# A change to a kernel

A Trainium2 kernel in Tile for eight cores. Each change is traced through the code before it is run; then its result is given, and at the end why.

## The inputs

From the reference program:

~~~python
kernel_name = 'mk_macaron_d1_jaxref_r8_f08bbd'
~~~

The reference program's inputs, by name, type and shape, before any split over the cores:

~~~text
L0_attn_x: bfloat16 [16, 256, 256]
L0_attn_Wq: bfloat16 [2048, 256]
L0_attn_Wk: bfloat16 [512, 256]
L0_attn_Wv: bfloat16 [512, 256]
L0_attn_Wo: bfloat16 [256, 2048]
L0_attn_qn_w: bfloat16 [128]
L0_attn_kn_w: bfloat16 [128]
L0_ffn_gate_w: bfloat16 [256, 768]
L0_ffn_up_w: bfloat16 [256, 768]
L0_ffn_down_w: bfloat16 [768, 256]
L0_ffn_gate_scale: bfloat16 [768]
L0_ffn_up_scale: bfloat16 [768]
L0_ffn_down_scale: bfloat16 [256]
~~~

## The kernel

This version passes the check below.

~~~python
import numpy as np
import ml_dtypes
import concourse.bass as bass
import concourse.tile as tile
from concourse import mybir
BF = mybir.dt.bfloat16
F32 = mybir.dt.float32
ALU = mybir.AluOpType
ACT = mybir.ActivationFunctionType
PSUM = bass.MemoryType.PSUM
D = 256
T = 256
HD = 128
NH = 16
NKV = 4
I = 768
NIT = I // 128
LN_EPS = 1e-5
RMS_EPS = 1e-6
def input_shard_spec():
    return {"L0_attn_x": (("core_a", "core_b", "hbm"), None, None)}
def _tables():
    inv = 1.0 / 10000.0 ** (np.arange(0, HD, 2, dtype=np.float32) / HD)
    fr = np.arange(T, dtype=np.float32)[:, None] * inv[None, :]
    emb = np.concatenate([fr, fr], axis=-1)
    sgn = np.where(np.arange(HD) < 64, -1.0, 1.0).astype(np.float32)
    cs = np.stack([np.cos(emb).T, sgn[:, None] * np.sin(emb).T], axis=1)
    ident = np.eye(HD, dtype=np.float32)
    p = np.arange(128)[:, None]
    q = np.arange(64)[None, :]
    m = ((p >= q) & (p <= q + 64)).astype(np.float32)
    m0 = (p <= q).astype(np.float32)
    mask = np.stack([m0, m, m, m], axis=1)
    neg = np.ascontiguousarray((mask.transpose(2, 1, 0) - 1.0) * 1e30)
    b = ml_dtypes.bfloat16
    return (cs.astype(np.float32), ident.astype(b), mask.astype(b), neg.astype(b))
def kernel(tc, ins, outs):
    nc = tc.nc
    V, S, G, PE, SP = nc.vector, nc.scalar, nc.gpsimd, nc.tensor, nc.sync
    x, Wq, Wk, Wv, Wo = (ins["L0_attn_" + n] for n in ("x", "Wq", "Wk", "Wv", "Wo"))
    out = outs[0]
    csn, cmn, mkn, ngn = _tables()
    cs_d = nc.inline_tensor(csn, name="cs_tab")
    cm_d = nc.inline_tensor(cmn, name="cm_tab")
    mk_d = nc.inline_tensor(mkn, name="mk_tab")
    ng_d = nc.inline_tensor(ngn, name="ng_tab")
    from contextlib import ExitStack
    es = ExitStack()
    with es:
        cp = es.enter_context(tc.tile_pool(name="const", bufs=1))
        wp = es.enter_context(tc.tile_pool(name="wts", bufs=1))
        tp = es.enter_context(tc.tile_pool(name="tmp", bufs=2))
        pp = es.enter_context(tc.tile_pool(name="ps", bufs=5, space=PSUM))
        ET = mybir.EngineType
        es.enter_context(tc.manual_schedule(engines={ET.PE, ET.Activation, ET.DVE, ET.Pool, ET.SP}))
        def mm_bank(shape, dt=F32):
            return pp.tile(shape, dt, name="mm")
        xt = cp.tile([128, 4, D], BF, name="xt")
        xsrc = x.rearrange("b (t p) d -> b p t d", p=128)
        cm = cp.tile([128, 128], BF, name="cm")
        ident = cm[:]
        gu = wp.tile([128, 2, 2, 2, 384], BF, name="gu", tag="rx2")
        gsrc = ins["L0_ffn_gate_w"].rearrange("(k p) (f i) -> f p k i", p=128, f=2)
        usrc = ins["L0_ffn_up_w"].rearrange("(k p) (f i) -> f p k i", p=128, f=2)
        dw = wp.tile([128, NIT, D], BF, name="dw")
        wqn = wp.tile([128, 24, D], BF, name="wqn", tag="rx0")
        won = wp.tile([128, 2, NH * HD], BF, name="won", tag="rx1")
        wqs = Wq.rearrange("(t p) d -> p t d", p=128)
        SP.dma_start(out=xt[:, 0:2], in_=xsrc[0])
        S.dma_start(out=cm[:], in_=cm_d[:])
        SP.dma_start(out=gu[:, 0, 0], in_=gsrc[0])
        S.dma_start(out=gu[:, 0, 1], in_=usrc[0])
        SP.dma_start(out=xt[:, 2:4], in_=xsrc[1])
        S.dma_start(out=gu[:, 1, 0], in_=gsrc[1])
        SP.dma_start(out=gu[:, 1, 1], in_=usrc[1])
        S.dma_start(out=wqn[:, 16:20], in_=Wk.rearrange("(t p) d -> p t d", p=128))
        SP.dma_start(out=dw[:], in_=ins["L0_ffn_down_w"].rearrange("(t p) d -> p t d", p=128))
        S.dma_start(out=wqn[:, 20:24], in_=Wv.rearrange("(t p) d -> p t d", p=128))
        for i in range(4):
            (SP if i % 2 else S).dma_start(out=wqn[:, 4 * i:4 * i + 4], in_=wqs[:, 4 * i:4 * i + 4])
        sml = cp.tile([128, 15], BF, name="sml")
        dsb = cp.tile([128, D], BF, name="dsb")
        cs = cp.tile([128, 2, T], F32, name="cs")
        mask = cp.tile([128, 4, 64], BF, name="mask")
        SP.dma_start(out=dsb[:], in_=ins["L0_ffn_down_scale"][:].partition_broadcast(128))
        SP.dma_start(out=cs[:], in_=cs_d[:])
        knw = ins["L0_attn_kn_w"].rearrange("(p o) -> p o", o=1)
        with nc.allow_non_contiguous_dma(reason="small"):
            G.dma_start(out=sml[:, 0:6], in_=ins["L0_ffn_gate_scale"].rearrange("(t p) -> p t", p=128))
            G.dma_start(out=sml[:, 6:12], in_=ins["L0_ffn_up_scale"].rearrange("(t p) -> p t", p=128))
            G.dma_start(out=sml[:, 12:13], in_=ins["L0_attn_qn_w"].rearrange("(p o) -> p o", o=1))
            G.dma_start(out=sml[:, 13:14], in_=knw)
            SP.dma_start(out=sml[0:64, 14:15], in_=knw[64:128])
            SP.dma_start(out=sml[64:128, 14:15], in_=knw[0:64])
        for t in range(2):
            SP.dma_start(out=won[:, t], in_=Wo.rearrange("(t p) d -> t p d", p=128)[t])
        SP.dma_start(out=mask[:], in_=mk_d[:])
        mhalf = cp.tile([128, 4], F32, name="mhalf")
        G.memset(mhalf[:], -0.5)
        eps_rms = cp.tile([128, 1], F32, name="eps_rms")
        V.memset(eps_rms[:], RMS_EPS)
        ones = cp.tile([128, 32], BF, name="ones")
        V.memset(ones[:], 1.0)
        def copy(eng, dst, src):
            if eng is S:
                S.copy(dst, src)
            else:
                eng.tensor_copy(out=dst, in_=src)
        class LN:
            def __init__(self, src, tts, dstT, off):
                self.src, self.tts, self.dstT, self.off = src, tts, dstT, off
                n = len(tts)
                self.mv = tp.tile([128, n, 2], F32, name="mv", bufs=8)
                self.ve = tp.tile([128, n], F32, name="ve", bufs=8)
                self.rs = tp.tile([128, n], F32, name="rs", bufs=8)
            def stats(self, j):
                st = tp.tile([128, 6], F32, name="st", bufs=4)
                V.bn_stats(out=st[:], in_=self.src[:, self.tts[j]])
                V.bn_aggr(out=self.mv[:, j], in_=st[:])
            def rstd(self):
                V.tensor_scalar(out=self.ve[:], in0=self.mv[:, :, 1], scalar1=LN_EPS, scalar2=None, op0=ALU.add)
                G.tensor_tensor(out=self.rs[:], in0=self.ve[:], in1=mhalf[:, 0:len(self.tts)], op=ALU.pow)
            def norm(self, again=False):
                if not again:
                    self.xn = [tp.tile([128, D], BF, name="xn", bufs=6) for _ in self.tts]
                for tt, j, xn in zip(self.tts, range(2), self.xn):
                    V.tensor_scalar(out=xn[:], in0=self.src[:, tt], scalar1=self.mv[:, j, 0:1], scalar2=self.rs[:, j:j + 1], op0=ALU.subtract, op1=ALU.mult)
            def transpose(self, eng):
                self.transpose_mm()
                self.transpose_copy(eng)
            def transpose_mm(self):
                n = len(self.tts)
                self.ps = ps = mm_bank([128, 2, n, 128], BF)
                for j in range(n):
                    for k in range(2):
                        PE.transpose(ps[:, k, j], self.xn[j][:, k * 128:(k + 1) * 128], ident)
            def transpose_copy(self, eng):
                n = len(self.tts)
                copy(eng, self.dstT[:, :, self.off:self.off + 128 * n].rearrange("p k (j t) -> p k j t", j=n), self.ps[:])
        U16 = mybir.dt.uint16
        def quant_c(src, n):
            e = tp.tile([128, n], BF, name="qe", tag="m", bufs=3)
            V.tensor_scalar(out=e[:].bitcast(U16), in0=src.bitcast(U16), scalar1=0x7F80, scalar2=None, op0=ALU.bitwise_and)
            c = tp.tile([128, n], BF, name="qc", tag="m", bufs=3)
            V.tensor_scalar(out=c[:], in0=e[:], scalar1=2.0 ** -6, scalar2=24.0, op0=ALU.max, op1=ALU.mult)
            return c
        guq = wp.tile([128, 2, 2, 2, 384], BF, name="guq")
        gu_ct = [None, None]
        def quant_gu_c(f):
            gu_ct[f] = quant_c(gu[:, f].rearrange("p i k c -> p (i k c)"), 1536)
        def quant_gu(f):
            src = gu[:, f].rearrange("p i k c -> p (i k c)")
            dst = guq[:, f].rearrange("p i k c -> p (i k c)")
            c = gu_ct[f]
            t = tp.tile([128, 1536], BF, name="qt", bufs=2)
            V.tensor_tensor(out=t[:], in0=src, in1=c[:], op=ALU.add)
            G.tensor_tensor(out=dst[:, 768:], in0=t[:, 768:], in1=c[:, 768:], op=ALU.subtract)
            V.tensor_tensor(out=dst[:, 0:768], in0=t[:, 0:768], in1=c[:, 0:768], op=ALU.subtract)
        wqT = wp.tile([128, 2, 24, 128], BF, name="wqT")
        def transpose_w(t4, eng):
            ps = mm_bank([128, 2, 4, 128], BF)
            for k in range(2):
                for i in range(4):
                    PE.transpose(ps[:, k, i], wqn[:, t4 * 4 + i, k * 128:(k + 1) * 128], ident)
            copy(eng, wqT[:, :, t4 * 4:t4 * 4 + 4], ps[:])
        woT = wp.tile([128, NH, D], BF, name="woT")
        def transpose_wo(h4, eng):
            ps = mm_bank([128, 4, 2, 128], BF)
            for hh in range(4):
                for t in range(2):
                    PE.transpose(ps[:, hh, t], won[:, t, (4 * h4 + hh) * 128:(4 * h4 + hh + 1) * 128], ident)
            copy(eng, woT[:, 4 * h4:4 * h4 + 4], ps[:].rearrange("p h t c -> p h (t c)"))
        class FFN:
            def __init__(self, srcT, res, dst):
                self.srcT, self.res, self.dst = srcT, res, dst
                self.fT = tp.tile([128, NIT, T], BF, name="fT")
                self.po = [None, None]
            def gate_up(self, it, j=None):
                n, lo = (T, 0) if j is None else (128, 128 * j)
                ps = mm_bank([128, 2, n])
                for i in range(2):
                    for k in range(2):
                        PE.matmul(ps[:, i], guq[:, it // 3, i, k, (it % 3) * 128:(it % 3 + 1) * 128], self.srcT[:, k, lo:lo + n], start=k == 0, stop=k == 1)
                sg = tp.tile([128, n], BF, name="sg%d" % n, bufs=4)
                S.activation(out=sg[:], in_=ps[:, 0], func=ACT.Silu, scale=gs[:, it:it + 1])
                V.scalar_tensor_tensor(out=self.fT[:, it, lo:lo + n], in0=ps[:, 1], scalar=us[:, it:it + 1], in1=sg[:], op0=ALU.mult, op1=ALU.mult)
            def down(self, j):
                self.down_mm(j)
                self.down_add(j)
            def down_mm(self, j):
                self.po[j] = po = pp.tile([128, D], F32, name="o", bufs=3)
                for it in range(NIT):
                    PE.matmul(po[:], self.fT[:, it, j * 128:(j + 1) * 128], dwq[:, it], start=it == 0, stop=it == NIT - 1)
            def down_add(self, j):
                V.tensor_tensor(out=self.dst[j], in0=self.po[j][:], in1=self.res[:, j], op=ALU.add)
        xnT1 = cp.tile([128, 2, 512], BF, name="xnT1")
        l0 = LN(xt, (0, 1), xnT1, 0)
        l1 = LN(xt, (2, 3), xnT1, 256)
        S.preload_act_table_set("silu_and_others")
        smf = cp.tile([128, 12], F32, name="smf")
        gs = smf[:, 0:6]
        us = smf[:, 6:12]
        dq0 = wp.tile([128, NIT * D], BF, name="dq0", tag="rx3")
        dsh = cp.tile([128, D], BF, name="dsh")
        dwq = wp.tile([128, NIT, D], BF, name="dwq")
        dwf = dw[:].rearrange("p a d -> p (a d)")
        dct = []
        def quant_down():
            dc = dct[0]
            dt = tp.tile([128, NIT * D], BF, name="qt", bufs=2)
            for eng, c in ((G, slice(768, 1536)), (V, slice(0, 768))):
                eng.tensor_tensor(out=dt[:, c], in0=dwf[:, c], in1=dc[:, c], op=ALU.add)
                eng.tensor_tensor(out=dq0[:, c], in0=dt[:, c], in1=dc[:, c], op=ALU.subtract)
        def scale_down(h):
            if h == 0:
                V.tensor_scalar(out=dsh[:], in0=dsb[:], scalar1=0.5, scalar2=None, op0=ALU.mult)
            V.tensor_tensor(out=dwq[:, 3 * h:3 * h + 3], in0=dq0[:, 768 * h:768 * h + 768].rearrange("p (a d) -> p a d", d=D),
                            in1=dsh[:].unsqueeze(1).to_broadcast([128, 3, D]), op=ALU.mult)
        x1 = cp.tile([128, 4, D], F32, name="x1")
        x2 = cp.tile([128, 4, D], F32, name="x2")
        f0 = FFN(xnT1[:, :, 0:256], xt[:, 0:2], [x1[:, j] for j in (0, 1)])
        f1 = FFN(xnT1[:, :, 256:512], xt[:, 2:4], [x1[:, j] for j in (2, 3)])
        xTs, khs, vts, cTs = [], [], [], []
        KEY0 = (0, 0, 64, 128)
        VT = (0, 0, 1, 2)
        for b in range(2):
            khs.append(cp.tile([128, 2, 4, T], BF, name="kh%d" % b))
            xTs.append(cp.tile([128, 2, T], BF, name="xT%d" % b))
            vts.append(cp.tile([128, 3, 512], BF, name="vt%d" % b))
            cTs.append(cp.tile([128, NH, T], BF, name="cT%d" % b))
        w1 = cp.tile([128, 3], F32, name="w1")
        tabs = cp.tile([128, 2, 2, T], BF, name="tabs")
        l2 = [LN(x1, (2 * b, 2 * b + 1), xTs[b], 0) for b in range(2)]
        def rope_tables():
            V.tensor_scalar(out=w1[:, 0:1], in0=sml[:, 12:13], scalar1=1.0, scalar2=None, op0=ALU.add)
            V.tensor_scalar(out=w1[:, 1:3], in0=sml[:, 13:15], scalar1=1.0, scalar2=HD ** -0.5, op0=ALU.add, op1=ALU.mult)
            G.tensor_scalar(out=tabs[:, 1, 0], in0=cs[:, 0], scalar1=w1[:, 1:2], scalar2=None, op0=ALU.mult)
            G.tensor_scalar(out=tabs[:, 1, 1], in0=cs[:, 1], scalar1=w1[:, 2:3], scalar2=None, op0=ALU.mult)
            G.tensor_scalar(out=tabs[:, 0, 0], in0=cs[:, 0], scalar1=w1[:, 0:1], scalar2=None, op0=ALU.mult)
            G.tensor_scalar(out=tabs[:, 0, 1], in0=cs[:, 1], scalar1=w1[:, 0:1], scalar2=-1.0, op0=ALU.mult, op1=ALU.mult)
        dp = es.enter_context(tc.tile_pool(name="dram", bufs=12, space=bass.MemoryType.DRAM))
        def to_dram(r, n):
            d = dp.tile([4, n], BF, name="rd")
            SP.dma_start(out=d[:], in_=r[0:128:32])
            return d
        def from_dram(dst, d):
            SP.dma_start(out=dst, in_=d[:].rearrange("h t -> (h t)").partition_broadcast(128))
        FAST_B = ()
        FAST_E = ()
        sel = cp.tile([128, 4, 128], BF, name="sel")
        G.memset(sel[:], 0.0)
        for h in range(4):
            G.memset(sel[32 * h:32 * h + 32, h], 1.0 / 32)
        def pe_broadcast(r, n):
            out = []
            for h2 in range(2):
                ps = mm_bank([128, 2, n])
                for hh in range(2):
                    PE.matmul(ps[:, hh], sel[:, 2 * h2 + hh], r[:], start=True, stop=True)
                out.append(ps)
            return out
        esum = cp.tile([128, 8, 2], F32, name="esum")
        rsum = cp.tile([128, 8], F32, name="rsum")
        tiny = cp.tile([128, 1], F32, name="tiny")
        G.memset(tiny[:], 2.0 ** -62)
        flag = cp.tile([1, 1], mybir.dt.int32, name="flag")
        class Bundle:
            def __init__(self, b, g):
                self.b, self.g = b, g
                self.i = 5 * b + (0 if g is None else g + 1)
                self.wcols = 16 if g is None else 4 * g
                self.fast_b = self.i in FAST_B
            def A(self, engs=(S, S)):
                xT = xTs[self.b]
                if self.g is None:
                    self.k2 = wp.tile([128, 2, 4, T], BF, name="k2%d" % self.b, tag="rx%d" % (2 + self.b))
                    qb = self.k2[:, 0]
                else:
                    qb = tp.tile([128, 4, T], BF, name="qb", bufs=6)[:]
                self.qb = qb
                for h2 in range(2):
                    ps = mm_bank([128, 2, T])
                    for hh in range(2):
                        for k in range(2):
                            PE.matmul(ps[:, hh], wqT[:, k, self.wcols + 2 * h2 + hh], xT[:, k, 0:T], start=k == 0, stop=k == 1)
                    copy(engs[h2], qb[:, 2 * h2:2 * h2 + 2], ps[:])
            def square(self, engs=(V, V)):
                self.sq = sq = tp.tile([128, 4, T], BF, name="sq", bufs=4)
                for h2 in range(2):
                    h = slice(2 * h2, 2 * h2 + 2)
                    engs[h2].tensor_tensor(out=sq[:, h], in0=self.qb[:, h], in1=self.qb[:, h], op=ALU.mult)
            def B(self):
                ss = pp.tile([128, T], F32, name="o", bufs=3)
                for h in range(4):
                    PE.matmul(ss[32 * h:32 * h + 32], ones[:], self.sq[:, h], start=True, stop=True, tile_position=(0, 32 * h))
                ln = tp.tile([128, T], F32, name="ln", bufs=2)
                self.r = r = tp.tile([128, T], BF, name="r", bufs=8)
                S.activation(out=ln[:], in_=ss[:], func=ACT.Ln, scale=1.0 / HD, bias=eps_rms[:])
                S.activation(out=r[:], in_=ln[:], func=ACT.Exp, scale=-0.5)
                if not self.fast_b:
                    self.rd = to_dram(r, T)
            def H(self):
                if self.fast_b:
                    self.rb = pe_broadcast(self.r, T)
                else:
                    self.rb = tp.tile([128, 4, T], BF, name="rb", bufs=5)
                    from_dram(self.rb[:].rearrange("p h t -> p (h t)"), self.rd)
            def swap_raw(self):
                for a, b in ((0, 64), (64, 0)):
                    SP.dma_start(out=self.k2[a:a + 64, 1], in_=self.k2[b:b + 64, 0])
            def CK(self):
                m = tp.tile([128, 2, 4, T], BF, name="m", tag="m", bufs=3)
                V.tensor_tensor(out=m[:], in0=self.k2[:], in1=tabs[:, 1].unsqueeze(2).to_broadcast([128, 2, 4, T]), op=ALU.mult)
                V.tensor_tensor(out=m[:, 0], in0=m[:, 0], in1=m[:, 1], op=ALU.add)
                for h2 in range(2) if self.fast_b else (slice(0, 4),):
                    h = slice(2 * h2, 2 * h2 + 2) if self.fast_b else h2
                    V.tensor_tensor(out=khs[self.b][:, 0, h], in0=m[:, 0, h], in1=self.rb[h2][:] if self.fast_b else self.rb[:], op=ALU.mult)
            def C(self):
                if self.g is None:
                    return self.CK()
                qb = self.qb
                if self.fast_b:
                    for h2 in range(2):
                        V.tensor_tensor(out=qb[:, 2 * h2:2 * h2 + 2], in0=qb[:, 2 * h2:2 * h2 + 2], in1=self.rb[h2][:], op=ALU.mult)
                else:
                    V.tensor_tensor(out=qb, in0=qb, in1=self.rb[:], op=ALU.mult)
                self.m = m = tp.tile([128, 2, 4, T], BF, name="m", tag="m", bufs=3)
                V.tensor_tensor(out=m[:], in0=qb.unsqueeze(1).to_broadcast([128, 2, 4, T]),
                                in1=tabs[:, 0].unsqueeze(2).to_broadcast([128, 2, 4, T]), op=ALU.mult)
            def K(self):
                kh = khs[self.b]
                for a, b in ((0, 64), (64, 0)):
                    SP.dma_start(out=kh[a:a + 64, 1], in_=kh[b:b + 64, 0])
            def D(self):
                g, mq, kh = self.g, self.m, khs[self.b]
                self.pt = pt = tp.tile([128, 4, 4, 64], BF, name="pt", bufs=6)
                for j2 in range(2):
                    ps = mm_bank([128, 2, 4, 64])
                    for jj in range(2):
                        j = 2 * j2 + jj
                        for i in range(2):
                            PE.matmul(ps[:, jj], kh[:, i, g, KEY0[j]:KEY0[j] + 128], mq[:, i, :, 64 * j:64 * j + 64], start=i == 0, stop=i == 1)
                    S.activation(out=pt[:, 2 * j2:2 * j2 + 2], in_=ps[:], func=ACT.Exp,
                                 accum_out=esum[:, 4 * self.b + g, j2:j2 + 1])
            def M(self, engs):
                for j2 in range(2):
                    p = self.pt[:, 2 * j2:2 * j2 + 2]
                    engs[j2].tensor_tensor(out=p, in0=p, in1=mask[:, 2 * j2:2 * j2 + 2].unsqueeze(2).to_broadcast([128, 2, 4, 64]), op=ALU.mult)
            def E(self):
                pl = pp.tile([128, 256], F32, name="o", bufs=3)
                for j in range(4):
                    PE.matmul(pl[32 * j:32 * j + 32], ones[:], self.pt[:, j].rearrange("p h q -> p (h q)"), start=True, stop=True, tile_position=(0, 32 * j))
                ll = tp.tile([128, 256], F32, name="ln", bufs=2)
                S.activation(out=ll[:], in_=pl[:], func=ACT.Ln, bias=tiny[:])
                self.rl = rl = tp.tile([128, 256], BF, name="r", bufs=8)
                k = 4 * self.b + self.g
                S.activation(out=rl[:], in_=ll[:], func=ACT.Exp, scale=-1.0, accum_out=rsum[:, k:k + 1])
                if self.i not in FAST_E:
                    self.rld = to_dram(rl, 256)
            def G(self):
                self.rlb = rlb = tp.tile([128, 4, 256], BF, name="rlb", bufs=5)
                if self.i in FAST_E:
                    for j2, ps in enumerate(pe_broadcast(self.rl, 256)):
                        copy(S, rlb[:, 2 * j2:2 * j2 + 2], ps[:])
                else:
                    from_dram(rlb[:].rearrange("p h t -> p (h t)"), self.rld)
            def F(self, j2):
                g = self.g
                ps = mm_bank([128, 2, 4, 64])
                for jj in range(2):
                    j = 2 * j2 + jj
                    PE.matmul(ps[:, jj], vts[self.b][:, VT[j], g * 128:(g + 1) * 128], self.pt[:, j], start=True, stop=True)
                V.tensor_tensor(out=cTs[self.b][:, 4 * g:4 * g + 4, 128 * j2:128 * j2 + 128].rearrange("p h (j q) -> p j h q", j=2),
                                in0=ps[:], in1=self.rlb[:, 2 * j2:2 * j2 + 2].rearrange("p j (h q) -> p j h q", h=4), op=ALU.mult)
        def check_sums(dst):
            V.tensor_scalar(out=esum[:], in0=esum[:], scalar1=2.0 ** 60, scalar2=None, op0=ALU.is_le)
            V.tensor_tensor(out=esum[:, :, 0], in0=esum[:, :, 0], in1=esum[:, :, 1], op=ALU.mult)
            V.scalar_tensor_tensor(out=dst, in0=rsum[:], scalar=2.0 ** 38, in1=esum[:, :, 0], op0=ALU.is_le, op1=ALU.mult)
        def raise_flag(ok):
            ps = pp.tile([32, 8, 8], F32, name="o", bufs=3)
            PE.matmul(ps[:], ones[:], ok, start=True, stop=True)
            cnt = tp.tile([1, 1], F32, name="cnt", bufs=1)
            V.tensor_reduce(out=cnt[:], in_=ps[0:1].rearrange("p a b -> p (a b)"), axis=mybir.AxisListType.X, op=ALU.min)
            V.tensor_scalar(out=flag[:], in0=cnt[:], scalar1=127.5, scalar2=None, op0=ALU.is_lt)
        def robust_attention(b):
            neg = tp.tile([64, 4, 128], BF, name="neg", bufs=1)
            SP.dma_start(out=neg[:], in_=ng_d[:])
            for g in range(4):
                u = Bundle(b, g)
                u.fast_b = True
                for st in "A square B H C".split():
                    getattr(u, st)()
                pt = tp.tile([128, 4, 4, 64], BF, name="pt", bufs=6)
                for h in range(4):
                    ps = mm_bank([64, 4, 128])
                    for j in range(4):
                        for i in range(2):
                            PE.matmul(ps[:, j], u.m[:, i, h, 64 * j:64 * j + 64], khs[b][:, i, g, KEY0[j]:KEY0[j] + 128], start=i == 0, stop=i == 1)
                    sm = tp.tile([64, 4, 128], F32, name="sm", tag="qt", bufs=2)
                    V.tensor_tensor(out=sm[:], in0=ps[:], in1=neg[:], op=ALU.add)
                    mx = tp.tile([64, 4], F32, name="mx")
                    V.tensor_reduce(out=mx[:], in_=sm[:], axis=mybir.AxisListType.X, op=ALU.max)
                    V.tensor_tensor(out=sm[:], in0=sm[:], in1=mx[:].unsqueeze(2).to_broadcast([64, 4, 128]), op=ALU.subtract)
                    S.activation(out=sm[:], in_=sm[:], func=ACT.Exp)
                    sl = tp.tile([64, 4], F32, name="sl")
                    V.tensor_reduce(out=sl[:], in_=sm[:], axis=mybir.AxisListType.X, op=ALU.add)
                    V.reciprocal(out=sl[:], in_=sl[:])
                    pb = tp.tile([64, 4, 128], BF, name="pb", tag="rb", bufs=5)
                    V.tensor_tensor(out=pb[:], in0=sm[:], in1=sl[:].unsqueeze(2).to_broadcast([64, 4, 128]), op=ALU.mult)
                    pT = mm_bank([128, 4, 64], BF)
                    for j in range(4):
                        PE.transpose(pT[:, j], pb[:, j], cm[0:64, 0:64])
                    S.copy(pt[:, :, h], pT[:])
                for j2 in range(2):
                    ps = mm_bank([128, 2, 4, 64])
                    for jj in range(2):
                        j = 2 * j2 + jj
                        PE.matmul(ps[:, jj], vts[b][:, VT[j], g * 128:(g + 1) * 128], pt[:, j], start=True, stop=True)
                    S.copy(cTs[b][:, 4 * g:4 * g + 4, 128 * j2:128 * j2 + 128].rearrange("p h (j q) -> p j h q", j=2), ps[:])
            for j in range(2):
                wo(b, j)
        def values(b, engs):
            for j in range(2):
                ps = mm_bank([128, 512])
                for k in range(2):
                    PE.matmul(ps[:], xTs[b][:, k, 128 * j:128 * j + 128], wqT[:, k, 20:24].rearrange("p a c -> p (a c)"), start=k == 0, stop=k == 1)
                copy(engs[j], vts[b][:, 2 * j], ps[:])
        def values_mid(b):
            vt = vts[b]
            SP.dma_start(out=vt[0:64, 1], in_=vt[64:128, 0])
            SP.dma_start(out=vt[64:128, 1], in_=vt[0:64, 2])
        wops = {}
        def wo_mm(b, j, g):
            tt = 2 * b + j
            if g == 0:
                wops[tt] = pp.tile([128, D], F32, name="o", bufs=3)
            for h in range(4 * g, 4 * g + 4):
                PE.matmul(wops[tt][:], cTs[b][:, h, j * 128:(j + 1) * 128], woT[:, h], start=h == 0, stop=h == NH - 1)
        def wo_add(b, j):
            tt = 2 * b + j
            V.tensor_tensor(out=x2[:, tt], in0=wops[tt][:], in1=x1[:, tt], op=ALU.add)
        def wo(b, j):
            for g in range(4):
                wo_mm(b, j, g)
            wo_add(b, j)
        us_ = [Bundle(b, g) for b in range(2) for g in (None, 0, 1, 2, 3)]
        xnT3 = [cp.tile([128, 2, T], BF, name="xnT3%d" % b) for b in range(2)]
        l3 = [LN(x2, (tt,), xnT3[tt // 2], tt % 2 * 128) for tt in range(4)]
        NOK = (0, 0, 8, 0)
        xo = [cp.tile([128, D + NOK[i]], BF, name="xo%d" % i) for i in range(4)]
        g0 = FFN(xnT3[0], x2[:, 0:2], [xo[j][:, 0:D] for j in (0, 1)])
        g1 = FFN(xnT3[1], x2[:, 2:4], [xo[j][:, 0:D] for j in (2, 3)])
        osrc = out.rearrange("(r b) (t p) d -> b t p r d", b=2, p=128)
        def gather(cc, i):
            cc.remote_dma_broadcast_einops(every[i][:], xo[i][:], remote_sem=cc.sems[i], repeat="R p f -> S p R f")
        def store(cc, i):
            cc.wait_inc(cc.sems[i], 16, acquire=[every[i][:]])
            SP.dma_start(out=osrc[i // 2, i % 2], in_=every[i][:, :, 0:D])
        collective = lambda: tc.collective(replica_groups=[list(range(8))], shared_outs=[e[:] for e in every], sems=4)
        def token(k, n, o):
            if k == "a":
                ln = (l0, l1)[n]
                ln.stats(0)
                ln.stats(1)
                ln.rstd()
            elif k == "b":
                (l0, l1)[n].norm()
            elif k == "c":
                (l0, l1)[n].transpose(o[0])
            elif k == "Q":
                quant_gu_c(n)
            elif k == "R":
                quant_gu(n)
            elif k == "U":
                dct.append(quant_c(dwf, NIT * D))
            elif k == "I":
                quant_down()
            elif k == "J":
                scale_down(n)
            elif k == "k":
                V.tensor_copy(out=smf[:], in_=sml[:, 0:12])
            elif k == "h":
                rope_tables()
            elif k in "pr":
                (f0, f1)["pr".index(k)].gate_up(n)
            elif k == "X":
                f0.down(n)
                l2[0].stats(n)
                if n:
                    l2[0].rstd()
            elif k == "L":
                l2[0].norm()
            elif k == "Y":
                l2[0].transpose(o[0])
            elif k == "z":
                S.preload_act_table_set("natural_log_exp_and_others")
            elif k == "u":
                us_[n].swap_raw()
            elif k == "v":
                values_mid(n)
            elif k == "A":
                us_[n].A(o)
            elif k == "S":
                us_[n].square(o)
            elif k == "K":
                us_[5 * n].K()
            elif k == "V":
                values(n, o)
            elif k == "M":
                us_[n].M(o)
            elif k in "BHCDEG":
                getattr(us_[n], k)()
            elif k in "Ff":
                us_[n].F("Ff".index(k))
            elif k == "w":
                transpose_w(n, o[0])
            elif k == "o":
                transpose_wo(n, o[0])
            elif k == "x":
                f1.down_mm(n)
            elif k == "y":
                f1.down_add(n)
                l2[1].stats(n)
                if n:
                    l2[1].rstd()
            elif k == "l":
                l2[1].norm()
            elif k == "t":
                l2[1].transpose(o[0])
            elif k == "W":
                tt, g = n // 4, n % 4
                wo_mm(tt // 2, tt % 2, g)
                if g == 3:
                    wo_add(tt // 2, tt % 2)
                    l3[tt].stats(0)
                    l3[tt].rstd()
            elif k == "N":
                l3[n].norm()
            elif k == "T":
                l3[n].transpose(o[0])
            elif k == "Z":
                S.preload_act_table_set("silu_and_others")
            elif k == "q":
                g0.gate_up(n)
            elif k == "g":
                g1.gate_up(n % 6, n // 6)
        order = """
            a0 Q0 R0 b0 c0:S k w4:S a1 Q1 R1 b1 U p0 p1 p2 I c1:S p3 p4 p5 w5:S J0 J1 r0 r1 X0 X1 h w0:S L r2 r3
            Y:V r4 r5 z w1:S A0:VS u0 x0 S0:VV A1:SS y0 B0 x1 H0 S1:VV w3:S y1 A2:VS B1 H1 S2:VG A4:VS w2:S S4:VG
            l o0:V o2:V B2 t:V C0 A3:SS H2 S3:GV B4 A5:SS u5 H4 S5:GG A6:VS B3 C1 K0 B5 D1 H3 S6:GG H5 C2 A7:VS
            M1:GV B6 S7:GG C4 H6 A8:SV E1 D2 o1:V B7 M2:GV A9:VS D4 V0:SV v0 G1 C3 H7 S8:GG D3 B8 S9:GG C5 E2 H8
            C6 M3:GG K1 M4:GG B9 C7 G2 D6 H9 E3 o3:V f1 E4 C8 G3 D7 M6:GG G4 V1:SV v1 F1 f2 M7:GG C9 E6 D8 G6 F2
            f3 f4 E7 W4 W5 D9 M8:GG F4 F3 W6 M9:GV E8 G7 W7 F6 E9 f6 W0 N1 W1 W2 G8 W3 f7 F7 N0 Z W12 f8 T1:S W8
            F8 G9 W13 F9 T0:S W9 f9 q4 W10 W11 W14 W15 q0 q1 q3 q2 q5 N2 N3 d0 T2:S T3:V d1 g11 g6 g3 g4 g0 g2 g1
            g5 g8 g7 g10 g9 d2 d3
        """
        toks = [(t[0], t[1:].split(":")) for t in order.split()]
        toks = [(k, int(a[0] or 0), [{"S": S, "V": V, "G": G}[e] for e in (a[1] if len(a) > 1 else "")]) for k, a in toks]
        first = [k for k, _, _ in toks].index("d")
        for t in toks[:first]:
            token(*t)
        every = [wp.tile([128, 8, D + NOK[i]], BF, name="every%d" % i, tag="rx%d" % i) for i in range(4)]
        with collective() as cc:
            last = None
            for k, n, o in toks[first:]:
                if k != "d":
                    token(k, n, o)
                    continue
                if n == 2:
                    check_sums(xo[2][:, D:D + 8])
                (g0 if n < 2 else g1).down(n % 2)
                gather(cc, n)
                if last is not None:
                    store(cc, last)
                last = n
            raise_flag(every[2][:, :, D:D + 8])
            store(cc, last)
        bad = nc.values_load(flag[0:1, 0:1], min_val=0, max_val=1)
        with tc.If(bad > 0, preferred_fallthrough_block=False):
            S.preload_act_table_set("natural_log_exp_and_others")
            for b in range(2):
                robust_attention(b)
                for ln in l3[2 * b:2 * b + 2]:
                    ln.stats(0)
                    ln.rstd()
                    ln.norm(True)
            S.preload_act_table_set("silu_and_others")
            for b, g in enumerate((g0, g1)):
                for ln in l3[2 * b:2 * b + 2]:
                    ln.transpose(V)
                for it in range(6):
                    g.gate_up(it)
                g.down(0)
                g.down(1)
            with collective() as cc:
                for i in range(4):
                    gather(cc, i)
                for i in range(4):
                    store(cc, i)
~~~

## The check

Each version is built for the chip and then run in the instruction-level simulator with its race detector on. The run must end, and the outputs must be finite and agree with the reference within bounds. A version can fail by a data race, a semaphore race, a deadlock, NaN or inf, wrong values, a read of memory that it has not written, or a refusal by the build. The simulator fills memory that was never written with NaN and refuses most reads of bytes that still belong to an earlier tile. Tile gives a tile its slot at its first write; tiles of one tag take their slots in the order in which the code first writes them, while other ready work may be reordered; a deadlock over slots is found when the kernel is built.

## Change 1, to the kernel above

~~~diff
--- before.py
+++ after.py
@@ -245,8 +245,8 @@
             return d
         def from_dram(dst, d):
             SP.dma_start(out=dst, in_=d[:].rearrange("h t -> (h t)").partition_broadcast(128))
-        FAST_B = ()
-        FAST_E = ()
+        FAST_B = (0,)
+        FAST_E = (3, 9)
         sel = cp.tile([128, 4, 128], BF, name="sel")
         G.memset(sel[:], 0.0)
         for h in range(4):
@@ -545,14 +545,14 @@
             elif k == "g":
                 g1.gate_up(n % 6, n // 6)
         order = """
-            a0 Q0 R0 b0 c0:S k w4:S a1 Q1 R1 b1 U p0 p1 p2 I c1:S p3 p4 p5 w5:S J0 J1 r0 r1 X0 X1 h w0:S L r2 r3
-            Y:V r4 r5 z w1:S A0:VS u0 x0 S0:VV A1:SS y0 B0 x1 H0 S1:VV w3:S y1 A2:VS B1 H1 S2:VG A4:VS w2:S S4:VG
-            l o0:V o2:V B2 t:V C0 A3:SS H2 S3:GV B4 A5:SS u5 H4 S5:GG A6:VS B3 C1 K0 B5 D1 H3 S6:GG H5 C2 A7:VS
-            M1:GV B6 S7:GG C4 H6 A8:SV E1 D2 o1:V B7 M2:GV A9:VS D4 V0:SV v0 G1 C3 H7 S8:GG D3 B8 S9:GG C5 E2 H8
-            C6 M3:GG K1 M4:GG B9 C7 G2 D6 H9 E3 o3:V f1 E4 C8 G3 D7 M6:GG G4 V1:SV v1 F1 f2 M7:GG C9 E6 D8 G6 F2
-            f3 f4 E7 W4 W5 D9 M8:GG F4 F3 W6 M9:GV E8 G7 W7 F6 E9 f6 W0 N1 W1 W2 G8 W3 f7 F7 N0 Z W12 f8 T1:S W8
-            F8 G9 W13 F9 T0:S W9 f9 q4 W10 W11 W14 W15 q0 q1 q3 q2 q5 N2 N3 d0 T2:S T3:V d1 g11 g6 g3 g4 g0 g2 g1
-            g5 g8 g7 g10 g9 d2 d3
+            a0 w4:S Q0 b0 R0 c0:S a1 Q1 k w5:S b1 R1 p0 U p2 w3:S c1:S I p1 p4 p3 p5 o0:S J0 J1 r5 r1 r2 w2:S X0
+            X1 w0:S r3 r0 r4 z L h w1:S o2:V o1:S x0 Y:V x1 y0 A0:SS y1 A1:SS u0 A2:SS S1:VV B1 l S2:GV S0:VV
+            A4:SV t:V B2 B0 A3:VS H1 A5:SS S4:GG H0 C0 H2 B4 S3:GG C1 A7:SS S5:VG S7:GG V0:SS u5 K0 C2 H4 B3
+            A6:SS S6:GG o3:V B5 v0 B7 A8:SV S8:VG D1 M1:GG C4 D2 H5 C5 H3 B6 H7 M2:GG C3 B8 D4 H6 K1 A9:SS E1 H8
+            E2 G1 S9:GG C7 D3 C6 B9 G2 M4:GG V1:VS D7 M3:GG E4 C8 H9 G4 D6 f1 M6:VV M7:GG F2 v1 E3 F1 D8 f2 E6 E7
+            C9 W4 G6 G3 f4 f3 W0 F4 W5 M8:GG E8 F3 D9 M9:VG W6 W7 W1 F6 W2 E9 f6 G7 W3 G8 f7 F7 f8 W8 G9 W12 N0 Z
+            W13 N1 f9 F8 W9 W14 F9 T0:S T1:S W15 W10 W11 q5 q3 q0 q2 q4 q1 N2 N3 d1 T2:V T3:S d0 g4 g9 g6 g10 g5
+            g11 g1 g8 g7 g0 g2 g3 d3 d2
         """
         toks = [(t[0], t[1:].split(":")) for t in order.split()]
         toks = [(k, int(a[0] or 0), [{"S": S, "V": V, "G": G}[e] for e in (a[1] if len(a) > 1 else "")]) for k, a in toks]
~~~

### Trace

1. The hunks.
   - Hunk 1 sets `FAST_B = (0,)` and `FAST_E = (3, 9)`. `us_[0]` now takes `pe_broadcast` in `H` (two `mm` PSUM banks, `sel`, `r`) and no `to_dram`. `us_[3]` and `us_[9]` take it in `G`, followed by `copy(S, rlb...)`.
   - Hunk 2 rewrites `order`. It touches rotating tags (`m`, `qb`, `sq`, `r`, `rb`, `pt`, `rlb`, `mm`, `o`, `xn` among them), the table preloads `z` and `Z`, and the `d` tokens. The `d` tokens go from d0 d1 d2 d3 to d1 d0 d3 d2, which changes the gathers, `cc.sems` and `every`.

2. Do the FAST indices match? `self.i = 5*b + (g+1 or 0)` equals the position in `us_`, so 0 is the K bundle of b=0, 3 is b0 g2 and 9 is b1 g3. `B` skips `self.rd` for 0, and `H` for 0 does not read `rd`. `E` and `G` test the same `FAST_E`. This closes.

3. Is `pe_broadcast` legal here? A [128,2,256] F32 tile is 2 KiB, one bank, and each matmul writes 256 columns with start and stop set. `sel` is filled by `G.memset` before any token. `r` has all 128 partitions, since `B` and `E` fill four 32-row strips. The multiply in `CK` has one PSUM input, `self.rb[h2][:]`, and one SBUF input; the Trainium skill's PSUM page allows VectorE one PSUM tensor input. Both banks are held only across the adjacent H0 C0, and the `mm` tag has five. The `G3` and `G9` copies read PSUM on ScalarE into a BF SBUF tile, which is legal.

4. Do producers precede consumers at the start? w4, w0, w1, w2, w3 and w5 all precede A0. p0..p5 follow R0, R1, c0 and `k` as each needs. X0 and X1 follow J0, J1 and p5. x0 follows r0..r5. The last Silu (r4) precedes `z`, and B1 follows `z`. `h` precedes C0. These close.

5. Attention ordering. u0 precedes C0 and K0 precedes D1. u5 precedes C5, then K1, then D7 and D6. V0, v0 precede f1; V1, v1 precede F6 and f6. Every M precedes its E, every E its G, every G its F and f (for example E3, G3, f3; E9, G9, f9). All Exp and Ln uses precede `Z`.

6. Slots, by the order of first writes.
   - `m` (3), after the tiles of Q0, Q1 and U: C0 C1 C2 C4 C5 C3 C7 C6 C8 C9. C5 needs D1, C8 needs D3 and C9 needs D7; each is earlier.
   - `qb` (6): A1 A2 A4 A3 A7 A6, then A8 after C1 and A9 after C2.
   - `sq` (4): S8 reuses S3's slot, and B3 is earlier.
   - `rb` (5): H7 is the sixth and reuses H1's slot after C1.
   - `pt` (6): D8 follows f1 and F1; D9 follows F2 and f2.
   - `rlb` (5): G7 reuses G1's slot, G8 G2's, and G9 G4's after f4 and F4.
   - `o` (3): ... E7 W4 W0 E8 E9 W8 W12. E9 comes after W7, which frees W4's bank, and W8 after W3, which frees W0's.
   No cycle appears.

7. Output projection. W5 follows f2, W6 f3, W7 f4, W1 F2, W2 F3, W3 F4. W12..W15 follow f6..f9, and W8..W11 follow F6..F9. Each group starts with g=0 and adds on g=3. N0..N3 follow W3, W7, W11 and W15; T0 and T1 precede the q tokens, T2 and T3 the g tokens.

8. The `d` loop by hand, with `last = None`:
   - d1: `g0.down(1)`, gather 1, no store, last = 1.
   - d0: `g0.down(0)`, gather 0, `store(cc, 1)`, last = 0.
   - d3: `g1.down(1)`, gather 3, `store(cc, 0)`, last = 3.
   - d2: `check_sums(xo[2][:, D:D + 8])`, `g1.down(0)`, gather 2, `store(cc, 3)`, last = 2.
   Each gather has its own `cc.sems[i]`, so the reordering does not mix counts.

9. What follows the loop? `raise_flag(every[2][:, :, D:D + 8])` and then `store(cc, last)`, with last = 2. Who orders the arrival of the other cores' bytes in `every[2]` before this read? The only wait on that arrival is in `store`: `cc.wait_inc(cc.sems[i], 16, acquire=[every[i][:]])`, called with i = 2 only after `raise_flag`. In the earlier order d3 came after d2, so `store(cc, 2)` ran inside the d3 trip, ahead of `raise_flag`, and the final store was of 3.

10. Does another line close it? The three waits already done are on `sems[1]`, `sems[0]` and `sems[3]`; their acquires name other `every` tiles. Completion of this core's own gather 2 would say nothing of the seven peers' writes into this core's slot. The Trainium skill's DMA page says that data has landed only once the full completion count has arrived, and that nothing orders DMAs across the engines, so `sems[3]` cannot stand in for `sems[2]`. The PE instruction `PE.matmul(ps[:], ones[:], ok, ...)` therefore reads columns 256..263 of each of the eight ranks' blocks while peers may still be writing them.

11. How does it show? The PE read and the remote writes touch the same SBUF bytes with no edge between them, on every schedule. If the read comes before arrival, it meets the `rx2` slot's unwritten bytes, or bytes left from `k2` of b=0, which would be an uninitialised or stale read. Whether the local gather's tracking delays the matmul is not visible in the printed lines; in either case the peers' writes stay unordered.

12. Weighing. The fast broadcasts, slots and attention ordering close. The fault is the read of `every[2]` ahead of its own wait, caused by ending on d2 while `raise_flag` comes before the last store. It is certain as an unordered access; a stale read is possible by timing and is the second candidate. The forecast is a data race on `every[2]` between the peers' remote writes and the flag matmul.

Verdict before the run: it fails with a data race (chance of passing: 4 in 100).

### Result

The version failed with a data race.

~~~text
concourse.bass_interp.WorkerRaceCondition: Worker process crashed during simulation: 1 (exit code 1), 2 (exit code 1), 3 (exit code 1), 6 (exit code 1), 7 (exit code 1), 8 (exit code 1)
Worker 1 raised bass_rust.RaceCondition: Multi-core race on every2_1363: prior op issued by core 0, current op issued by core 0 (detected on core 0)
READ(every2_1363) without proper synchronization with prior op WRITE(every2_1363) that updates collective_2_88 to 2, but this READ only waited on collective_2_88 >= 0.
Prior Instruction I-1514 :  PL RemoteDMABroadcastHostgenTriggerAnt wait:S[DVE_88]>=167 out=[dt.bfloat16@every2_1363_set:[[2112, 128], [1, 2112]]] in=[dt.bfloat16@xo2_213_set:[[264, 128], [1, 264]]] contiguous_bytes=528 remote_sem=103 remote_sem_name=collective_2_88 local_sem_update=SyncUpdate(sync_type='semaphore', id=129, ant_name='DMAHOSTGEN0_88', update_mode='sem-add-imm', update_value=16, update_reg=None) src_stride_d=0 src_stride_i=262144 src_stride_j=0 dst_stride_s=528 dst_stride_i=262144 dst_stride_j=0 dim_i=128 dim_j=1 dst_shared=False cce=0 cce_dtype=0 replica_group_size=8 port_peer_o [cut]
Current Instruction I-1518 :  PE Matmult wait:S[DMAHOSTGEN0_88]>=32 out=[dt.float32@o_1517_set:[[64, 32], [1, 64]]] in=[dt.bfloat16@every2_1363_set+256:[[2112, 128], [264, 8], [1, 8]], dt.bfloat16@ones_147_set:[[32, 128], [1, 32]]] start_tensor_calc=True stop_tensor_calc=True tile_size=(128, 32) tile_position=(0, 0) ldweights=False  update:S[PE_88]++1 layer=timed_kernel
Prior Instruction Traceback:
File "kernel.py", line 572, in kernel
gather(cc, n)
File "kernel.py", line 455, in gather
cc.remote_dma_broadcast_einops(every[i][:], xo[i][:], remote_sem=cc.sems[i], repeat="R p f -> S p R f")
E
~~~

## Trying a fix

Step 9 found it. The READ is I-1518, the flag matmul in `raise_flag`; the WRITE is I-1514, gather 2. The matmul waits for `DMAHOSTGEN0_88` at 32 but for `collective_2_88` only at 0, because `store(cc, last)` with `last` 2 announces that count afterwards.

~~~diff
--- before.py
+++ after.py
@@ -574,6 +574,6 @@
                     store(cc, last)
                 last = n
+            store(cc, last)
             raise_flag(every[2][:, :, D:D + 8])
-            store(cc, last)
         bad = nc.values_load(flag[0:1, 0:1], min_val=0, max_val=1)
         with tc.If(bad > 0, preferred_fallthrough_block=False):
~~~

The final `store` now declares the count of 16 on `cc.sems[2]` and acquires `every[2]` before the flag matmul is written, so that read waits for all eight senders. The order of `d` tokens and the fast broadcasts stay. No tile, slot or semaphore is added, and the store and the matmul only read `every[2]`. What remains is a fault that the race hid, such as wrong values from the new order, which steps 2 to 7 make unlikely. Chance of passing: 93 in 100.

The patched version passed the check.

The run confirms that the final `store(cc, last)` written ahead of `raise_flag` suffices; the patched version was not run on a chip. The patch cures the fault, for the matmul now waits for the arrivals in `every[2]`. It keeps the whole change and adds no other order, but the flag still depends on the gather that `order` puts last. Ending `order` on `d2 d3` would also mend it (not run with this change), at the cost of a part of the change.

## Why change 1 failed

By the tools' facts, `wait_inc` orders later accesses to its `acquire` buffers, not ones written before it, and each pushing sender adds 2, 16 in all. In the passing kernel `d2 d3` protected the flag matmul: trip d3 ran `store(cc, 2)` before `raise_flag`.

On a chip this would harm too (not run): no count orders the senders' writes before the read. Stale columns can give a wrong `cnt`, and cores could disagree on `flag` and enter the `tc.If`, with its second collective, differently.

The trace in hindsight. The cause was right. Step 9 decided it, by running the `d` loop of step 8 to its end. Step 11 is false in "the `rx2` slot's unwritten bytes": `every[2]` needs 8·264·2 = 4224 bytes per partition and `gu`, first in `rx2`, wrote 6144, so the slot is stale, not unwritten; `k2` covers 4096, so the last rank's flags sit on `gu` bytes. Step 10's argument that own-gather completion does not help fits the message: the matmul waited for this core's own sends and was still reported. That wait also answers step 11's question whether the local gather's tracking delays the matmul: it does. Step 12 forecast a race with the peers' writes; the pair reported is core 0's own push into its own `every[2]` and its own matmul, under the same missing wait. Whether a stale read occurs stays open: no run shows it. The trace named no separate second fault, and the patched version passed with the slots, the fast broadcasts and the order of the change in place, so none was hidden from this check.

To carry over. A read of a gathered tile waits for the arrivals when it is written after the `wait_inc` that names the tile in `acquire`; written ahead of it, as here, it does not. When a change moves gathers, their `wait_inc` calls or such reads, check each read against that rule; where stores lag by one trip, follow the last trip into the code after the loop.
